# First version of a fused graph-attention and layer-norm kernel: hand-synchronised five-engine pipeline over row chunks with fp8 mask codes, plus a guarded general path

A Trainium2 kernel in raw Bass, reviewed for correctness before it was run.

## The reference

~~~python
import numpy as np
import jax
import jax.numpy as jnp
def _softmax(x, axis=-1):
    return jax.nn.softmax(x, axis=axis)
def _gelu(x):
    return jax.nn.gelu(x, approximate=True)
def _silu(x):
    return jax.nn.silu(x)
def _sigmoid(x):
    return jax.nn.sigmoid(x)
def _layernorm(x, axis=-1, eps=1e-05):
    m = jnp.mean(x, axis=axis, keepdims=True)
    v = jnp.var(x, axis=axis, keepdims=True)
    return (x - m) / jnp.sqrt(v + eps)
def _scatter_add(tgt, idx, src, axis=0):
    return tgt.at[idx].add(src)
def _segment_sum(src, seg, n):
    return jax.ops.segment_sum(src, seg, n)
kernel_name = 'mk_adj_resnorm_d1_adj_r2_8a946d'
def setup_inputs(seed: int=0):
    np.random.seed(seed)
    _w = jnp.asarray
    def _rec_inputs():
        import jax
        import jax.numpy as jnp
        _gk = jax.random.key(seed)
        x = -9.806e-05 + 1 * jax.random.normal(jax.random.fold_in(_gk, 1), (4096, 64), jnp.float32)
        _a = jax.random.bernoulli(jax.random.fold_in(_gk, 2), 0.00195312, (4096, 4096))
        adj = _a.astype(jnp.int32)
        return (x, adj)
    x, adj = _rec_inputs()
    def _L0_gnn_setup():
        import jax, jax.numpy as jnp
        import numpy as np
        N = 4096
        D = 64
        NEG_INF = -9000000000000000.0
        LEAKY_SLOPE = 0.01
        key = jax.random.key(seed)
        k1, k2, k3 = jax.random.split(key, 3)
        h = jax.random.normal(k1, (N, D), dtype=jnp.float32)
        adj = jax.random.randint(k2, (N, N), 0, 2, dtype=jnp.int32)
        bound = float(np.sqrt(6.0 / (2 * D + 1)))
        a = jax.random.uniform(k3, (2 * D, 1), dtype=jnp.float32, minval=-bound, maxval=bound)
        return {'h': h, 'adj': adj, 'a': a}
    _L0_gnn_all = _L0_gnn_setup()
    _L0_gnn_in = {k: v for k, v in _L0_gnn_all.items() if k in ('a',)}
    del _L0_gnn_all
    return {'x': x, 'adj': adj, 'L0_gnn_a': _L0_gnn_in['a']}
def reference(x, adj, L0_gnn_a):
    import jax
    import jax.numpy as jnp
    def _L0_gnn_ref(h, adj, a):
        import jax, jax.numpy as jnp
        import numpy as np
        N = 4096
        D = 64
        NEG_INF = -9000000000000000.0
        LEAKY_SLOPE = 0.01
        a1 = a[:D, 0]
        a2 = a[D:, 0]
        src = h @ a1
        dst = h @ a2
        e = src[:, None] + dst[None, :]
        e = jnp.where(e > 0, e, LEAKY_SLOPE * e)
        e = jnp.where(adj > 0, e, NEG_INF)
        attention = jax.nn.softmax(e, axis=1)
        h_prime = attention @ h
        return h_prime
    x = _layernorm(x + _L0_gnn_ref(x, adj, L0_gnn_a), axis=-1)
    return x
_drawn_inputs = setup_inputs
def setup_inputs(seed=0):
    import zlib
    import numpy as np
    out = dict(_drawn_inputs(seed))
    spreads = {}
    factors = {}
    for name, (base, spread) in spreads.items():
        noise = np.random.default_rng([zlib.crc32(name.encode()), seed]).standard_normal(out[name].shape)
        drawn = base * np.exp(spread * noise) if base else spread * noise
        out[name] = jnp.asarray(drawn.astype(out[name].dtype))
    for name, factor in factors.items():
        out[name] = (out[name] * factor).astype(out[name].dtype)
    return out
~~~

## The kernel

A first version; none has passed the check yet.

The kernel computes masked graph attention, the residual and the layer norm for 4096 nodes. It splits exp(leaky(s+d)) into a row factor and a column factor on each side of zero. Each adjacency block is transposed on the tensor engine and turned into a bf16 code whose two bytes are fp8 selectors, which then multiply hi/lo fp16 copies of the scaled features. Eight chunks of 512 rows run as a rotated software pipeline: slab loads, transposes two groups ahead, mask cleaning on ScalarE, thresholds and selection on VectorE, and the row epilogue mostly on GpSimd. A flag sends inputs outside the safe range to a slower exact path.

~~~python
from contextlib import ExitStack
import concourse.bass as bass
from concourse import mybir
import numpy as np
ALU = mybir.AluOpType
ACT = mybir.ActivationFunctionType
AX_X = mybir.AxisListType.X
F32 = mybir.dt.float32
F16 = mybir.dt.float16
BF16 = mybir.dt.bfloat16
FP8 = mybir.dt.float8e4
I32 = mybir.dt.int32
RMAX = bass.bass_isa.ReduceOp.max
P = 128
SLOPE = 0.01
NEG_INF = -9000000000000000.0
EPS = 1e-5
ABOVE = 1.0
ABOVE_BYTE = 1.875
BELOW = float(np.array([0x00B80000], np.uint32).view(np.float32)[0])
BELOW_BYTE = -1.0
G_SCALE = 2048.0
MAX_SPREAD = 9.0
MIN_X, MAX_X = 0.5, 16.0
def gat_layernorm(nc, x, adj, a, out):
    N, D = x.shape
    NB = N // P
    T = 4
    CR = T * P
    C = N // CR
    SLABS = 4
    SW = N // SLABS
    PAIR = 2
    GROUPS = NB // PAIR
    GPS = GROUPS // SLABS
    LAG = 2
    W = D + 1
    RB = 4
    COPY_AT = 5
    ROT = 13
    x_j = x.rearrange("(b p) d -> p b d", p=P)
    x_i = x.rearrange("(c p t) d -> p c (t d)", p=P, t=T)
    adj_i = adj.rearrange("(c p t) j -> c p t j", p=P, t=T)
    out_i = out.rearrange("(c p t) d -> c p (t d)", p=P, t=T)
    a_row = a.rearrange("(a n) o -> o a n", a=2)
    a_col = a.rearrange("(a n) o -> n (a o)", a=2)
    with ExitStack() as ctx:
        def sb(name, shape, dt):
            return ctx.enter_context(nc.sbuf_tensor(name, shape, dt))
        def pb(name, shape, dt):
            return ctx.enter_context(nc.psum_tensor(name, shape, dt))
        def sem(name):
            return ctx.enter_context(nc.semaphore(name))
        ring = sb("ring", [P, SLABS, T, SW], I32)
        ident = sb("ident", [P, P], F32)
        ones = sb("ones", [P, P], F32)
        xj = sb("xj", [P, NB, W], F32)
        xi = sb("xi", [P, C, T * D], F32)
        xt = sb("xt", [D, N], F32)
        a_rows = sb("a_rows", [P, 2, D], F32)
        a_cols = sb("a_cols", [D, 2], F32)
        a_rep = sb("a_rep", [D, 2, P], F32)
        d = sb("d", [P, NB], F32)
        s = sb("s", [P, NB], F32)
        nd = sb("nd", [P, NB], F32)
        stats = sb("stats", [P, 3], F32)
        top = sb("top", [P, 3], F32)
        bias = sb("bias", [P, 2], F32)
        spread = sb("spread", [P, 4], F32)
        flag = sb("flag", [P, 1], I32)
        e12 = sb("e12", [P, 2, NB], F32)
        u = sb("u", [P, 3, NB], F32)
        ff = sb("ff", [P, NB, 2], F32)
        g32 = sb("g32", [P, 2, NB, W], F32)
        g = sb("g", [P, 2, NB, 2, W], F16)
        tree = sb("tree", [P, NB // 2, W], F32)
        mean_row = sb("mean_row", [P, W], F32)
        s_all = sb("s_all", [P, C, CR], F32)
        thr = sb("thr", [P, 2, PAIR, CR], BF16)
        clean = sb("clean", [P, RB, PAIR, CR], BF16)
        code = sb("code", [P, RB, PAIR, CR], BF16)
        prod = code[:, :, :, :].rearrange("p r b i -> p (r b i)").bitcast(F32).rearrange("p (b d) -> p b d", d=D)
        prod_i = clean[:, :, :, :].rearrange("p r b i -> p (r b i)").bitcast(F32).rearrange("p (b d) -> p b d", d=D)
        sums = sb("sums", [P, T, 2, 2, W], F32)
        scaled = sb("scaled", [P, T, 2, 2, W], F32)
        planes = sb("planes", [P, T, 2, W], F32)
        total = sb("total", [P, T, W], F32)
        empty = sb("empty", [P, T], F32)
        fill = sb("fill", [P, T, W], F32)
        full = sb("full", [P, T, W], F32)
        rden = sb("rden", [P, T], F32)
        att = sb("att", [P, T, D], F32)
        z = sb("z", [P, T, D], F32)
        zsum = sb("zsum", [P, T], F32)
        mean = sb("mean", [P, T], F32)
        zc = sb("zc", [P, T, D], F32)
        sq = sb("sq", [P, T, D], F32)
        vsum = sb("vsum", [P, T], F32)
        var = sb("var", [P, T], F32)
        dev = sb("dev", [P, T], F32)
        rstd = sb("rstd", [P, T], F32)
        res = sb("res", [P, T, D], F32)
        gadj = ring[:, 0, :, :].rearrange("p t w -> p (t w)")
        gd = ring[:, 1, :, :].rearrange("p t w -> p (t w)").bitcast(F32)
        ge = ring[:, 2, :, :].rearrange("p t w -> p (t w)").bitcast(F32)
        gt = ring[:, 3, :, :].rearrange("p t w -> p (t w)").bitcast(F32)
        gx = sb("gx", [P, D], F32)
        gv = sb("gv", [P, 10], F32)
        gy = sb("gy", [P, 4, D], F32)
        pt = pb("pt", [P, 2, PAIR * CR], F32)
        acc = pb("acc", [P, T, 512], F32)
        xj_loaded = [sem(f"xj_loaded{q}") for q in range(4)]
        xi_loaded = sem("xi_loaded")
        a_loaded = sem("a_loaded")
        slab_loaded = [sem(f"slab_loaded{k}") for k in range(SLABS)]
        group_transposed = sem("group_transposed")
        mask_clean = sem("mask_clean")
        thr_ready = sem("thr_ready")
        code_ready = sem("code_ready")
        products_done = sem("products_done")
        sums_copied = sem("sums_copied")
        consts_ready = sem("consts_ready")
        ones_ready = sem("ones_ready")
        x_transposed = sem("x_transposed")
        xt_copied = sem("xt_copied")
        a_rep_ready = sem("a_rep_ready")
        s_summed = sem("s_summed")
        s_copied = sem("s_copied")
        dot_d = sem("dot_d")
        nd_ready = sem("nd_ready")
        stats_ready = sem("stats_ready")
        top_ready = sem("top_ready")
        bias_ready = sem("bias_ready")
        e_ready = sem("e_ready")
        e_scaled = sem("e_scaled")
        g32_ready = sem("g32_ready")
        ghi_ready = sem("ghi_ready")
        g_ready = sem("g_ready")
        flag_step = sem("flag_step")
        flag_ready = sem("flag_ready")
        prod_i_ready = sem("prod_i_ready")
        s_ready = sem("s_ready")
        u_step = sem("u_step")
        u_ready = sem("u_ready")
        f_ready = sem("f_ready")
        ff_ready = sem("ff_ready")
        tree_step = sem("tree_step")
        tree_ready = sem("tree_ready")
        mean_summed = sem("mean_summed")
        mean_ready = sem("mean_ready")
        pool_step = sem("pool_step")
        den_ready = sem("den_ready")
        rden_ready = sem("rden_ready")
        z_ready = sem("z_ready")
        zsum_ready = sem("zsum_ready")
        sq_ready = sem("sq_ready")
        vsum_ready = sem("vsum_ready")
        var_ready = sem("var_ready")
        dev_ready = sem("dev_ready")
        rstd_ready = sem("rstd_ready")
        res_ready = sem("res_ready")
        res_stored = sem("res_stored")
        sums_scaled = sem("sums_scaled")
        total_ready = sem("total_ready")
        gen_d = sem("gen_d")
        gen_d_copied = sem("gen_d_copied")
        gen_loaded = sem("gen_loaded")
        gen_step = sem("gen_step")
        gen_masked = sem("gen_masked")
        gen_weights = sem("gen_weights")
        gen_turned = sem("gen_turned")
        gen_copied = sem("gen_copied")
        gen_summed = sem("gen_summed")
        gen_var = sem("gen_var")
        gen_dev = sem("gen_dev")
        gen_res = sem("gen_res")
        gen_stored = sem("gen_stored")
        block = ctx.enter_context(nc.Block())
        def general(eng):
            eng.wait_ge(flag_ready, 1)
            return eng.If(eng.value_load(flag[0:1, 0:1], min_val=0, max_val=1) > 0)
        @block.sync
        def _(sp):
            for q in range(4):
                bq = NB // 4
                sp.dma_start(xj[:, q * bq:(q + 1) * bq, 0:D], x_j[:, q * bq:(q + 1) * bq, :]).then_inc(xj_loaded[q], 16)
            def load(c, k):
                sp.dma_start(ring[:, k, :, :], adj_i[c, :, :, k * SW:(k + 1) * SW]).then_inc(slab_loaded[k], 16)
            for k in range(SLABS):
                load(0, k)
            with sp.Fori(1, C) as c:
                for k in range(SLABS):
                    sp.wait_ge(group_transposed, c * GROUPS + ((k + 1) * GPS - GROUPS))
                    load(c, k)
            with general(sp):
                sp.wait_ge(group_transposed, C * GROUPS)
                sp.wait_ge(res_stored, C * 16)
                with sp.Fori(0, NB) as k:
                    sp.wait_ge(gen_stored, k * 16)
                    sp.dma_start(gadj, adj.rearrange("(k p) j -> k p j", p=P)[k]).then_inc(gen_loaded, 16)
                    sp.dma_start(gx[:, :], x.rearrange("(k p) d -> k p d", p=P)[k]).then_inc(gen_loaded, 16)
                    sp.wait_ge(gen_res, k + 1)
                    sp.dma_start(out.rearrange("(k p) d -> k p d", p=P)[k], gy[:, 3, :]).then_inc(gen_stored, 16)
                sp.wait_ge(gen_stored, NB * 16)
        @block.tensor
        def _(pe):
            def transposes(c, gr):
                n = c * GROUPS + gr
                k, col = gr // GPS, (gr % GPS) * PAIR * P
                if gr % GPS == 0:
                    pe.wait_ge(slab_loaded[k], (c + 1) * 16)
                if not (isinstance(n, int) and n < 2):
                    pe.wait_ge(mask_clean, n - 1)
                for b in range(PAIR):
                    for t in range(T):
                        last = nc.tensor.transpose(pt[:, gr % 2, b * CR + t * P:b * CR + (t + 1) * P],
                                                   ring[:, k, t, col + b * P:col + (b + 1) * P].bitcast(F32),
                                                   ident[:, :])
                last.then_inc(group_transposed, 1)
            def products(c, gr):
                n = c * GROUPS + gr
                pe.wait_ge(code_ready, n + 1)
                if gr == 0:
                    pe.wait_ge(sums_copied, c)
                for b in range(PAIR):
                    blk = gr * PAIR + b
                    for t in range(T):
                        both = code[:, gr % RB, b, t * P:(t + 1) * P].bitcast(FP8).rearrange("p (i h) -> p h i", h=2)
                        nc.tensor.matmul(acc[:, t, 0:2 * W], both[:, 1, :],
                                         g[:, 0, blk, :, :].rearrange("p h w -> p (h w)"),
                                         start=(blk == 0), stop=(blk == NB - 1), skip_group_check=True)
                        last = nc.tensor.matmul(acc[:, t, 2 * W:4 * W], both[:, 0, :],
                                                g[:, 1, blk, :, :].rearrange("p h w -> p (h w)"),
                                                start=False, stop=(blk == NB - 1), skip_group_check=True)
                last.then_inc(products_done, 1)
            pe.wait_ge(consts_ready, 3)
            for q in range(4):
                pe.wait_ge(xj_loaded[q], 16)
                for h in range(2):
                    for m in range(4):
                        b = q * 8 + h * 4 + m
                        bank = acc[0:D, q, m * P:(m + 1) * P] if h == 0 else \
                            pt[0:D, q // 2, (q % 2) * 512 + m * P:(q % 2) * 512 + (m + 1) * P]
                        last = nc.tensor.transpose(bank, xj[:, b, 0:D], ident[:, :])
                    last.then_inc(x_transposed, 1)
            pe.wait_ge(a_rep_ready, 1)
            for c in range(C):
                pe.wait_ge(xt_copied, c + 1)
                bank = acc[:, c // 2, :] if c % 2 == 0 else pt[:, c // 4, (c // 2 % 2) * 512:(c // 2 % 2 + 1) * 512]
                nc.tensor.matmul(bank, a_rep[:, 0, :],
                                 xt[:, c * CR:(c + 1) * CR].rearrange("n (p t) -> n t p", t=T),
                                 start=True, stop=True).then_inc(s_summed, 1)
            pe.wait_ge(tree_ready, 1)
            pe.wait_ge(s_copied, 1)
            nc.tensor.matmul(acc[:, 0, 0:W], ones[:, :], tree[:, 0, :], start=True, stop=True).then_inc(mean_summed, 1)
            pe.wait_ge(s_copied, C)
            for gr in range(LAG):
                transposes(0, gr)
            pe.wait_ge(mean_ready, 1)
            pe.wait_ge(g_ready, 2)
            def chunk(c, more):
                for gr in range(GROUPS):
                    if gr + LAG < GROUPS:
                        transposes(c, gr + LAG)
                    elif more:
                        transposes(c + 1, gr + LAG - GROUPS)
                    products(c, gr)
            with pe.Fori(0, C - 1) as c:
                chunk(c, True)
            chunk(C - 1, False)
            with general(pe):
                pe.wait_ge(sums_copied, C)
                for q in range(8):
                    if q >= 1:
                        pe.wait_ge(gen_d_copied, q)
                    nc.tensor.matmul(acc[:, 0, :], a_rep[:, 1, :], xt[:, q * 512:(q + 1) * 512],
                                     start=True, stop=True).then_inc(gen_d, 1)
                pe.wait_ge(gen_d_copied, 8)
                with pe.Fori(0, NB) as k:
                    pe.wait_ge(gen_weights, k + 1)
                    for h in range(2):
                        pe.wait_ge(gen_copied, k * 2 + h)
                        for m in range(16):
                            last = nc.tensor.transpose(pt[:, m // 8, (m % 8) * P:(m % 8 + 1) * P],
                                                       ge[:, (h * 16 + m) * P:(h * 16 + m + 1) * P], ident[:, :])
                        last.then_inc(gen_turned, 1)
                    pe.wait_ge(gen_copied, k * 2 + 2)
                    for b in range(NB):
                        last = nc.tensor.matmul(acc[:, 0, 0:D], gt[:, b * P:(b + 1) * P], xj[:, b, 0:D],
                                                start=(b == 0), stop=(b == NB - 1))
                    last.then_inc(gen_summed, 1)
        @block.scalar
        def _(act):
            with nc.allow_non_contiguous_dma(reason="256 bytes of a"):
                act.dma_start(a_cols[:, :], a_col).then_inc(a_loaded, 16)
            act.dma_start(a_rows[:, :, :], a_row.to_broadcast([P, 2, D])).then_inc(a_loaded, 16)
            act.dma_start(xi[:, :, :], x_i).then_inc(xi_loaded, 16)
            for c in range(C):
                act.wait_ge(x_transposed, c + 1)
                bank = acc[0:D, c // 2, :] if c % 2 == 0 else \
                    pt[0:D, c // 4, (c // 2 % 2) * 512:(c // 2 % 2 + 1) * 512]
                nc.scalar.copy(xt[:, c * CR:(c + 1) * CR], bank).then_inc(xt_copied, 1)
            act.wait_ge(bias_ready, 2)
            nc.scalar.activation(e12[:, 0, :], d[:, :], ACT.Exp, bias=bias[:, 0:1], scale=1.0).then_inc(e_ready, 1)
            nc.scalar.activation(e12[:, 1, :], d[:, :], ACT.Exp, bias=bias[:, 1:2], scale=SLOPE).then_inc(e_ready, 1)
            for c in range(C):
                act.wait_ge(s_summed, c + 1)
                bank = acc[:, c // 2, :] if c % 2 == 0 else pt[:, c // 4, (c // 2 % 2) * 512:(c // 2 % 2 + 1) * 512]
                nc.scalar.copy(s_all[:, c, :], bank).then_inc(s_copied, 1)
            for w in range(2):
                act.wait_ge(g32_ready, w + 1)
                nc.scalar.copy(g[:, w, :, 0, :], g32[:, w, :, :]).then_inc(ghi_ready, 1)
            act.wait_ge(mean_summed, 1)
            nc.scalar.copy(mean_row[:, :], acc[:, 0, 0:W]).then_inc(mean_ready, 1)
            act.wait_ge(u_ready, 2)
            nc.scalar.activation(u[:, 0, :], u[:, 1, :], ACT.Exp, scale=1.0 - SLOPE).then_inc(f_ready, 1)
            act.wait_ge(f_ready, 1)
            nc.scalar.mul(ff[:, :, 0], u[:, 0, :], 1.0 / ABOVE_BYTE).then_inc(ff_ready, 1)
            nc.scalar.activation(u[:, 1, :], u[:, 2, :], ACT.Exp, scale=SLOPE - 1.0).then_inc(f_ready, 1)
            act.wait_ge(f_ready, 2)
            nc.scalar.mul(ff[:, :, 1], u[:, 1, :], 1.0 / BELOW_BYTE).then_inc(ff_ready, 1)
            def clean_mask(c, gr):
                n = c * GROUPS + gr
                act.wait_ge(group_transposed, n + 1)
                if not (isinstance(n, int) and n < RB):
                    act.wait_ge(code_ready, n + (1 - RB))
                nc.scalar.activation(clean[:, gr % RB, :, :].rearrange("p b i -> p (b i)"),
                                     pt[:, gr % 2, :].bitcast(I32), ACT.Relu).then_inc(mask_clean, 1)
            def copy_sums(c):
                act.wait_ge(products_done, (c + 1) * GROUPS)
                act.wait_ge(sums_scaled, c)
                nc.scalar.copy(sums[:, :, :, :, :].rearrange("p t a h w -> p t (a h w)"),
                               acc[:, :, 0:4 * W]).then_inc(sums_copied, 1)
            def deviation(c):
                act.wait_ge(var_ready, c + 1)
                nc.scalar.activation(dev[:, :], var[:, :], ACT.Sqrt).then_inc(dev_ready, 1)
            for gr in range(ROT):
                clean_mask(0, gr)
            with act.Fori(0, C - 1) as c:
                for gr in range(ROT, GROUPS):
                    clean_mask(c, gr)
                for gr in range(ROT):
                    clean_mask(c + 1, gr)
                    if gr == COPY_AT:
                        copy_sums(c)
                    if gr == ROT - 1:
                        deviation(c)
            for gr in range(ROT, GROUPS):
                clean_mask(C - 1, gr)
            copy_sums(C - 1)
            deviation(C - 1)
            with general(act):
                with act.Fori(0, NB) as k:
                    act.wait_ge(gen_masked, k + 1)
                    nc.scalar.activation(ge, ge, ACT.Exp, bias=gv[:, 2:3], scale=1.0,
                                         accum_out=gv[:, 3:4]).then_inc(gen_weights, 1)
                    act.wait_ge(gen_var, k + 1)
                    nc.scalar.activation(gv[:, 8:9], gv[:, 7:8], ACT.Sqrt).then_inc(gen_dev, 1)
        @block.vector
        def _(dve):
            def threshold(c, gr):
                for b in range(PAIR):
                    blk = gr * PAIR + b
                    nc.vector.tensor_scalar(thr[:, gr % 2, b, :], s_all[:, c, :], nd[:, blk:blk + 1], BELOW,
                                            ALU.is_gt, ALU.max).then_inc(thr_ready, 1)
            def select(c, gr):
                n = c * GROUPS + gr
                dve.wait_ge(thr_ready, (n + 1) * PAIR)
                dve.wait_ge(mask_clean, n + 1)
                if not (isinstance(n, int) and n < RB):
                    dve.wait_ge(products_done, n + (1 - RB))
                nc.vector.tensor_tensor(code[:, gr % RB, :, :], clean[:, gr % RB, :, :], thr[:, gr % 2, :, :],
                                        ALU.min).then_inc(code_ready, 1)
            dve.wait_ge(consts_ready, 3)
            dve.wait_ge(a_loaded, 32)
            for w in range(2):
                last = nc.vector.tensor_copy(a_rep[:, w, :], a_cols[:, w:w + 1].to_broadcast([D, P]))
            last.then_inc(a_rep_ready, 1)
            for q in range(4):
                dve.wait_ge(xj_loaded[q], 16)
            nc.vector.tensor_tensor(prod[:, :, :], xj[:, :, 0:D],
                                    a_rows[:, 1:2, :].to_broadcast([P, NB, D]), ALU.mult).then_inc(dot_d, 1)
            nc.vector.tensor_reduce(stats[:, 2:3], xj[:, :, 0:D], mybir.AxisListType.XY, ALU.max,
                                    apply_absolute_value=True)
            dve.wait_ge(dot_d, 1)
            nc.vector.tensor_reduce(d[:, :], prod[:, :, :], AX_X, ALU.add).then_inc(dot_d, 1)
            dve.wait_ge(dot_d, 2)
            nc.vector.tensor_scalar(nd[:, :], d[:, :], -1.0, None, ALU.mult).then_inc(nd_ready, 1)
            nc.vector.tensor_reduce(stats[:, 0:1], d[:, :], AX_X, ALU.max)
            dve.wait_ge(nd_ready, 1)
            nc.vector.tensor_reduce(stats[:, 1:2], nd[:, :], AX_X, ALU.max).then_inc(stats_ready, 1)
            dve.wait_ge(top_ready, 1)
            nc.vector.tensor_scalar(bias[:, 0:1], top[:, 0:1], -1.0, None, ALU.mult).then_inc(bias_ready, 1)
            nc.vector.tensor_scalar(bias[:, 1:2], top[:, 0:1], -SLOPE, None, ALU.mult).then_inc(bias_ready, 1)
            dve.wait_ge(e_ready, 2)
            nc.vector.tensor_scalar(e12[:, :, :], e12[:, :, :], G_SCALE, None, ALU.mult).then_inc(e_scaled, 1)
            dve.wait_ge(e_scaled, 1)
            for w in range(2):
                nc.vector.tensor_tensor(g32[:, w, :, :], xj[:, :, :],
                                        e12[:, w, :].unsqueeze(2).to_broadcast([P, NB, W]),
                                        ALU.mult).then_inc(g32_ready, 1)
            for w in range(2):
                dve.wait_ge(ghi_ready, w + 1)
                nc.vector.tensor_tensor(g[:, w, :, 1, :], g32[:, w, :, :], g[:, w, :, 0, :],
                                        ALU.subtract).then_inc(g_ready, 1)
            dve.wait_ge(prod_i_ready, 1)
            nc.vector.tensor_reduce(s[:, :], prod_i[:, :, :], AX_X, ALU.add).then_inc(s_ready, 1)
            dve.wait_ge(s_ready, 1)
            nc.vector.tensor_scalar(u[:, 0, :], s[:, :], top[:, 0:1], None, ALU.add).then_inc(u_step, 1)
            dve.wait_ge(u_step, 1)
            nc.vector.tensor_scalar(u[:, 1, :], u[:, 0, :], 0.0, None, ALU.min).then_inc(u_ready, 1)
            nc.vector.tensor_scalar(u[:, 2, :], u[:, 0, :], 0.0, None, ALU.max).then_inc(u_ready, 1)
            nc.vector.tensor_scalar(spread[:, 0:1], top[:, 0:1], top[:, 1:2], MAX_SPREAD, ALU.add,
                                    ALU.is_le).then_inc(flag_step, 1)
            nc.vector.tensor_scalar(spread[:, 1:2], top[:, 2:3], MIN_X, None, ALU.is_ge).then_inc(flag_step, 1)
            dve.wait_ge(flag_step, 2)
            nc.vector.scalar_tensor_tensor(out=spread[:, 2:3], in0=top[:, 2:3], scalar=MAX_X, in1=spread[:, 1:2],
                                           op0=ALU.is_le, op1=ALU.mult).then_inc(flag_step, 1)
            dve.wait_ge(flag_step, 3)
            nc.vector.tensor_tensor(spread[:, 3:4], spread[:, 0:1], spread[:, 2:3], ALU.mult).then_inc(flag_step, 1)
            dve.wait_ge(flag_step, 4)
            nc.vector.tensor_scalar(flag[:, :], spread[:, 3:4], -1.0, 1.0, ALU.mult, ALU.add).then_inc(flag_ready, 1)
            def recip_den(c):
                dve.wait_ge(den_ready, c + 1)
                nc.vector.reciprocal(rden[:, :], full[:, :, D]).then_inc(rden_ready, 1)
            def sum_z(c):
                dve.wait_ge(z_ready, c + 1)
                nc.vector.tensor_reduce(zsum[:, :], z[:, :, :], AX_X, ALU.add).then_inc(zsum_ready, 1)
            def sum_sq(c):
                dve.wait_ge(sq_ready, c + 1)
                nc.vector.tensor_reduce(vsum[:, :], sq[:, :, :], AX_X, ALU.add).then_inc(vsum_ready, 1)
            def recip_dev(c):
                dve.wait_ge(dev_ready, c + 1)
                nc.vector.reciprocal(rstd[:, :], dev[:, :]).then_inc(rstd_ready, 1)
            dve.wait_ge(s_copied, 1)
            threshold(0, 0)
            for gr in range(ROT):
                if gr == 0:
                    dve.wait_ge(s_copied, C)
                threshold(0, gr + 1)
                select(0, gr)
            with dve.Fori(0, C - 1) as c:
                for gr in range(ROT, GROUPS):
                    threshold(c, gr + 1) if gr + 1 < GROUPS else threshold(c + 1, 0)
                    select(c, gr)
                for gr in range(ROT):
                    if gr == COPY_AT + 3:
                        recip_den(c)
                    if gr == COPY_AT + 4:
                        sum_z(c)
                    if gr == COPY_AT + 6:
                        sum_sq(c)
                    threshold(c + 1, gr + 1)
                    select(c + 1, gr)
                recip_dev(c)
            for gr in range(ROT, GROUPS):
                if gr + 1 < GROUPS:
                    threshold(C - 1, gr + 1)
                select(C - 1, gr)
            recip_den(C - 1)
            sum_z(C - 1)
            sum_sq(C - 1)
            recip_dev(C - 1)
            with general(dve):
                chain = [0]
                for q in range(8):
                    dve.wait_ge(gen_d, q + 1)
                    nc.vector.tensor_copy(gd[:, q * 512:(q + 1) * 512], acc[:, 0, :]).then_inc(gen_d_copied, 1)
                dve.wait_ge(gen_d_copied, 8)
                STEPS = 16
                with dve.Fori(0, NB) as k:
                    def link(ins):
                        chain[0] += 1
                        ins.then_inc(gen_step, 1)
                        dve.wait_ge(gen_step, k * STEPS + chain[0])
                    dve.wait_ge(gen_loaded, (k + 1) * 32)
                    link(nc.vector.tensor_tensor(gy[:, 0, :], gx[:, :], a_rows[:, 0, :], ALU.mult))
                    link(nc.vector.tensor_reduce(gv[:, 0:1], gy[:, 0, :], AX_X, ALU.add))
                    link(nc.vector.tensor_scalar(gt, gd, gv[:, 0:1], None, ALU.add))
                    link(nc.vector.scalar_tensor_tensor(out=ge, in0=gt, scalar=SLOPE, in1=gt,
                                                        op0=ALU.mult, op1=ALU.max))
                    link(nc.vector.scalar_tensor_tensor(out=gt, in0=gadj, scalar=0.0, in1=ge,
                                                        op0=ALU.is_gt, op1=ALU.mult))
                    link(nc.vector.tensor_scalar(ge, gadj, 0.0, -1.0, ALU.is_gt, ALU.add))
                    link(nc.vector.scalar_tensor_tensor(out=ge, in0=ge, scalar=-NEG_INF, in1=gt,
                                                        op0=ALU.mult, op1=ALU.add))
                    link(nc.vector.tensor_reduce(gv[:, 1:2], ge, AX_X, ALU.max))
                    nc.vector.tensor_scalar(gv[:, 2:3], gv[:, 1:2], -1.0, None, ALU.mult).then_inc(gen_masked, 1)
                    for h in range(2):
                        dve.wait_ge(gen_turned, k * 2 + h + 1)
                        nc.vector.tensor_copy(gt[:, h * 2048:(h + 1) * 2048],
                                              pt[:, :, :].rearrange("p a w -> p (a w)")).then_inc(gen_copied, 1)
                    dve.wait_ge(gen_summed, k + 1)
                    link(nc.vector.reciprocal(gv[:, 4:5], gv[:, 3:4]))
                    link(nc.vector.scalar_tensor_tensor(out=gy[:, 1, :], in0=acc[:, 0, 0:D], scalar=gv[:, 4:5],
                                                        in1=gx[:, :], op0=ALU.mult, op1=ALU.add))
                    link(nc.vector.tensor_reduce(gv[:, 5:6], gy[:, 1, :], AX_X, ALU.add))
                    link(nc.vector.tensor_scalar(gv[:, 6:7], gv[:, 5:6], -1.0 / D, None, ALU.mult))
                    link(nc.vector.tensor_scalar(gy[:, 2, :], gy[:, 1, :], gv[:, 6:7], None, ALU.add))
                    link(nc.vector.tensor_tensor(gy[:, 0, :], gy[:, 2, :], gy[:, 2, :], ALU.mult))
                    link(nc.vector.tensor_reduce(gv[:, 5:6], gy[:, 0, :], AX_X, ALU.add))
                    nc.vector.tensor_scalar(gv[:, 7:8], gv[:, 5:6], 1.0 / D, EPS, ALU.mult,
                                            ALU.add).then_inc(gen_var, 1)
                    dve.wait_ge(gen_dev, k + 1)
                    link(nc.vector.reciprocal(gv[:, 9:10], gv[:, 8:9]))
                    nc.vector.tensor_scalar(gy[:, 3, :], gy[:, 2, :], gv[:, 9:10], None, ALU.mult).then_inc(gen_res, 1)
                    assert chain[0] == STEPS
        @block.gpsimd
        def _(pool):
            nc.gpsimd.memset(ident[:, :], 0.0).then_inc(ones_ready, 1)
            nc.gpsimd.memset(xj[:, :, D:W], 1.0).then_inc(consts_ready, 1)
            pool.wait_ge(ones_ready, 1)
            nc.gpsimd.affine_select(out=ident[:, :], in_=ident[:, :], compare_op=ALU.not_equal, fill=1.0, base=0,
                                    pattern=[[-1, P]], channel_multiplier=1).then_inc(consts_ready, 1)
            nc.gpsimd.memset(ones[:, :], 1.0).then_inc(consts_ready, 1)
            for q in range(4):
                pool.wait_ge(xj_loaded[q], 16)
            pool.wait_ge(consts_ready, 3)
            half = NB // 2
            nc.gpsimd.tensor_tensor(tree[:, :, :], xj[:, 0:half, :], xj[:, half:NB, :], ALU.add).then_inc(tree_step, 1)
            pool.wait_ge(stats_ready, 1)
            nc.gpsimd.partition_all_reduce(top[:, :], stats[:, :], P, RMAX).then_inc(top_ready, 1)
            steps = 1
            while half > 1:
                half //= 2
                pool.wait_ge(tree_step, steps)
                ins = nc.gpsimd.tensor_tensor(tree[:, 0:half, :], tree[:, 0:half, :], tree[:, half:2 * half, :],
                                              ALU.add)
                ins.then_inc(tree_step if half > 1 else tree_ready, 1)
                steps += 1
            pool.wait_ge(xi_loaded, 16)
            pool.wait_ge(a_loaded, 32)
            nc.gpsimd.tensor_tensor(prod_i[:, :, :], xi[:, :, :].rearrange("p c (t d) -> p (c t) d", t=T),
                                    a_rows[:, 0:1, :].to_broadcast([P, NB, D]), ALU.mult).then_inc(prod_i_ready, 1)
            pool.wait_ge(ff_ready, 2)
            pool.wait_ge(mean_ready, 1)
            STEPS = 8
            with pool.Fori(0, C) as c:
                chain = [0]
                def link(ins):
                    chain[0] += 1
                    ins.then_inc(pool_step, 1)
                    pool.wait_ge(pool_step, c * STEPS + chain[0])
                pool.wait_ge(sums_copied, c + 1)
                nc.gpsimd.tensor_tensor(scaled[:, :, :, :, :].rearrange("p t a h w -> p t a (h w)"),
                                        sums[:, :, :, :, :].rearrange("p t a h w -> p t a (h w)"),
                                        ff[:, bass.ds(c * T, T), :].unsqueeze(3).to_broadcast([P, T, 2, 2 * W]),
                                        ALU.mult).then_inc(sums_scaled, 1)
                pool.wait_ge(sums_scaled, c + 1)
                link(nc.gpsimd.tensor_tensor(planes[:, :, :, :].rearrange("p t h w -> p t (h w)"),
                                             scaled[:, :, 0, :, :].rearrange("p t h w -> p t (h w)"),
                                             scaled[:, :, 1, :, :].rearrange("p t h w -> p t (h w)"), ALU.add))
                link(nc.gpsimd.tensor_tensor(total[:, :, :], planes[:, :, 0, :], planes[:, :, 1, :], ALU.add))
                link(nc.gpsimd.tensor_scalar(empty[:, :], total[:, :, D], 0.0, None, ALU.is_equal))
                link(nc.gpsimd.tensor_tensor(fill[:, :, :], mean_row[:, :].unsqueeze(1).to_broadcast([P, T, W]),
                                             empty[:, :].unsqueeze(2).to_broadcast([P, T, W]), ALU.mult))
                nc.gpsimd.tensor_tensor(full[:, :, :], total[:, :, :], fill[:, :, :], ALU.add).then_inc(den_ready, 1)
                pool.wait_ge(den_ready, c + 1)
                pool.wait_ge(rden_ready, c + 1)
                link(nc.gpsimd.tensor_tensor(att[:, :, :], full[:, :, 0:D],
                                             rden[:, :].unsqueeze(2).to_broadcast([P, T, D]), ALU.mult))
                nc.gpsimd.tensor_tensor(z[:, :, :], att[:, :, :],
                                        xi[:, c, :].rearrange("p (t d) -> p t d", t=T), ALU.add).then_inc(z_ready, 1)
                pool.wait_ge(zsum_ready, c + 1)
                link(nc.gpsimd.tensor_scalar(mean[:, :], zsum[:, :], 1.0 / D, None, ALU.mult))
                link(nc.gpsimd.tensor_tensor(zc[:, :, :], z[:, :, :],
                                             mean[:, :].unsqueeze(2).to_broadcast([P, T, D]), ALU.subtract))
                nc.gpsimd.tensor_tensor(sq[:, :, :], zc[:, :, :], zc[:, :, :], ALU.mult).then_inc(sq_ready, 1)
                pool.wait_ge(vsum_ready, c + 1)
                nc.gpsimd.tensor_scalar(var[:, :], vsum[:, :], 1.0 / D, EPS, ALU.mult, ALU.add).then_inc(var_ready, 1)
                pool.wait_ge(rstd_ready, c + 1)
                pool.wait_ge(res_stored, c * 16)
                link(nc.gpsimd.tensor_tensor(res[:, :, :], zc[:, :, :],
                                             rstd[:, :].unsqueeze(2).to_broadcast([P, T, D]), ALU.mult))
                pool.dma_start(out_i[c], res[:, :, :].rearrange("p t d -> p (t d)")).then_inc(res_stored, 16)
                assert chain[0] == STEPS
            pool.wait_ge(res_stored, C * 16)
def kernel(x, adj, L0_gnn_a):
    import numpy as _np
    import concourse.bacc as _bacc
    from concourse import mybir as _mybir
    from concourse.bass_utils import run_bass_kernel_spmd as _run
    nc = _bacc.Bacc("TRN2", target_bir_lowering=False, num_devices=1)
    arrays, args = {}, []
    for name, value in (("x", x), ("adj", adj), ("a", L0_gnn_a)):
        value = _np.ascontiguousarray(value)
        arrays[f"in_{name}"] = value
        args.append(nc.dram_tensor(f"in_{name}", value.shape, _mybir.dt.from_np(value.dtype),
                                   kind="ExternalInput").ap())
    out = nc.dram_tensor("out_0", tuple(x.shape), _mybir.dt.float32, kind="ExternalOutput").ap()
    gat_layernorm(nc, *args, out)
    result = _run(nc, [arrays], core_ids=[0])
    return result.results[0]["out_0"]
~~~

## The check

The check is the build for the chip, then a run in the instruction-level simulator with its race detector on. The run must end, and the outputs must be finite and agree with the reference within bounds. The ways it can end:

A. it passes
B. a data race: two accesses to the same memory (SBUF, PSUM or DRAM) that nothing orders, a PSUM bank conflict among them
C. a semaphore race: a wait that different increments can meet, or an increment or clear that is not ordered with a wait and can change what the wait sees
D. deadlock or hang: instructions wait on each other for ever, whether the build finds the cycle, the simulator stops, or the run times out
E. NaN or inf turns up in an output or on the way
F. wrong values: finite, but they differ from the reference by more than the check allows
G. a read of memory that was never written or still holds another tile's data, or an access out of bounds
H. the build refuses the kernel: no space, an operand or instruction that the hardware rules do not allow, or a check of the builder such as low-precision accumulation
I. the chip stops the program with an error

## The review, before the run

**Sizes.** C=8, GROUPS=16, GPS=4, W=65. SBUF comes to about 193 KiB per partition. `pt` and `acc` take four PSUM banks each, so all eight are used. `prod` and `prod_i` exactly fill `code` and `clean` (8192 bytes).

**Numerics.** 1.0 in bf16 is 0x3F80: the high byte is 1.875 in fp8 and the low byte is -0. `BELOW` is 0x00B8: the low byte is -1.0 and the high byte is 0. Both match `ABOVE_BYTE` and `BELOW_BYTE`. The row factors with `u = s + max d` are right. fp16 stays below 16·2048 = 32768. Empty rows get `mean_row` with denominator 4096, as in the reference. The spread of `d` should be near 7, so the flag is 0 and the general path is skipped.

**PSUM flags.** Per bank, only the first matmul of block 0 has `start`. The second half uses `start=False` on cleared bits and so overwrites. By the Trainium skill's PSUM page this sharing of a bank is sound.

**Prologue.**
- Bank c is transposed into, copied (`xt_copied`), refilled by the s matmul, then copied again (`s_copied`). Each step has its wait.
- The mean matmul waits `s_copied >= 1`, and the products wait `mean_ready`.
- The alias of `clean` is ordered through `prod_i_ready`, `s_ready` and `u_ready`.
- The alias of `code` is ordered by `dot_d`.
- The tree adds wait on `tree_step` 1 to 4 correctly.

**Rings.**
- Slab reuse waits `(c-1)*16 + (k+1)*4` transposes, and each slab has its own semaphore.
- `pt` slots wait `mask_clean >= n-1`.
- `clean` waits `code_ready >= n-3`, and `code` waits `products_done >= n-3`.
- A `thr` slot is rewritten right after the `select` that read it, on the same in-order engine. The read after write is covered by `thr_ready`.
- The a_rep and stats writes rely on in-order VectorE completion behind the last increment.

**Hand-over of `acc` between chunks: the least trusted place.** There is one `acc`. PE guards its reuse in `products` with `if gr == 0: pe.wait_ge(sums_copied, c)`. ScalarE gives that increment in `copy_sums(c)`, which it issues only at `if gr == COPY_AT`, after `clean_mask(c + 1, 5)`.

Follow chunk 0 into chunk 1:
- PE ends chunk 0 with transposes (1,0) and (1,1), since `LAG = 2`.
- It starts chunk 1 with transposes (1,2). These wait `mask_clean >= 17`, which `clean_mask(1,0)` meets. `group_transposed` becomes 19.
- Next is `products(1,0)`, which waits `sums_copied >= 1`.
- ScalarE cleans (1,0), (1,1) and (1,2), needing `group_transposed` 17, 18 and 19.
- `clean_mask(1,3)` needs 20. That is transposes (1,3), which PE issues at gr=1, after `products(1,0)`.
- `copy_sums(0)`, the only source of `sums_copied` 1, stands behind `clean_mask(1,3)`, (1,4) and (1,5).

PE waits for ScalarE and ScalarE waits for PE. Both streams are in program order, and nothing else increments either semaphore. The pull-ahead of weight loads described on the skill's TensorE page does not move transposes past a wait. VectorE stops at `mask_clean`, GpSimd at `sums_copied >= 1`, and SP at the next slab's `group_transposed`.

The position is safe only if every clean ahead of the copy uses transposes that precede `products(c+1,0)`. That means groups 0 to 2, so `COPY_AT` must be at most `LAG`; it is 5. A second accumulator would also remove the cycle, but `pt` and `acc` already fill PSUM.

**Earlier failures.** Build risks are the fp8-by-fp16 matmul, the 3-D moving operand for s, and int32 operands in the unused path. None contradicts a rule on the pages. No unordered pair was found in the prologue or chunk 0.

Chances: A 2%, B 4%, C 1%, D 86%, E 1%, F 1%, G 1%, H 4%, I 0%.

Forecast: D

## The result

The version failed with a data race.

~~~text
RaceCondition: Single-core race (core 0)
WRITE(thr) without proper synchronization with prior op READ(thr) which is DVE instruction #29, but this WRITE is only synchronized with DVE instructions through #26.
Prior Instruction I-1497 : DVE TensorTensor wait:S[mask_clean]>=1 out=[dt.bfloat16@code_set:[[4096, 128], [1, 1024]]] in=[dt.bfloat16@clean_set:[[4096, 128], [1, 1024]], dt.bfloat16@thr_set:[[2048, 128], [1, 1024]]] op=AluOpType.min  update:S[code_ready]++1
Current Instruction I-1498 : DVE TensorScalarPtr out=[dt.bfloat16@thr_set:[[2048, 128], [1, 512]]] in=[dt.float32@s_all_set:[[4096, 128], [1, 512]], dt.float32@nd_set+4:[[32, 128], [1, 1]], 0.000000000000000000000000000000000000016897731293070383] op0=AluOpType.is_gt reverse0=False op1=AluOpType.max reverse1=False apply_transpose=False is_tensor_scalar_addr=False is_scalar_tensor_tensor=False is_tensor_tensor_scan=False negate_second_output=False  update:S[thr_ready]++1
~~~

## The repair

A later version passed the same check. Against the failing version:

~~~diff
--- before.py
+++ after.py
@@ -36,7 +36,7 @@
     LAG = 2
     W = D + 1
     RB = 4
-    COPY_AT = 5
+    COPY_AT = LAG - 1
     ROT = 13
     x_j = x.rearrange("(b p) d -> p b d", p=P)
     x_i = x.rearrange("(c p t) d -> p c (t d)", p=P, t=T)
@@ -76,7 +76,7 @@
         tree = sb("tree", [P, NB // 2, W], F32)
         mean_row = sb("mean_row", [P, W], F32)
         s_all = sb("s_all", [P, C, CR], F32)
-        thr = sb("thr", [P, 2, PAIR, CR], BF16)
+        thr = sb("thr", [P, RB, PAIR, CR], BF16)
         clean = sb("clean", [P, RB, PAIR, CR], BF16)
         code = sb("code", [P, RB, PAIR, CR], BF16)
         prod = code[:, :, :, :].rearrange("p r b i -> p (r b i)").bitcast(F32).rearrange("p (b d) -> p b d", d=D)
@@ -86,8 +86,8 @@
         planes = sb("planes", [P, T, 2, W], F32)
         total = sb("total", [P, T, W], F32)
         empty = sb("empty", [P, T], F32)
-        fill = sb("fill", [P, T, W], F32)
-        full = sb("full", [P, T, W], F32)
+        fill = sb("fill", [P, T, D], F32)
+        full = sb("full", [P, T, D], F32)
         rden = sb("rden", [P, T], F32)
         att = sb("att", [P, T, D], F32)
         z = sb("z", [P, T, D], F32)
@@ -96,7 +96,9 @@
         zc = sb("zc", [P, T, D], F32)
         sq = sb("sq", [P, T, D], F32)
         vsum = sb("vsum", [P, T], F32)
-        var = sb("var", [P, T], F32)
+        den = sb("den", [P, T], F32)
+        eps = sb("eps", [P, 1], F32)
+        inv_d = sb("inv_d", [P, T], F32)
         dev = sb("dev", [P, T], F32)
         rstd = sb("rstd", [P, T], F32)
         res = sb("res", [P, T, D], F32)
@@ -155,7 +157,6 @@
         zsum_ready = sem("zsum_ready")
         sq_ready = sem("sq_ready")
         vsum_ready = sem("vsum_ready")
-        var_ready = sem("var_ready")
         dev_ready = sem("dev_ready")
         rstd_ready = sem("rstd_ready")
         res_ready = sem("res_ready")
@@ -204,7 +205,7 @@
                 sp.wait_ge(gen_stored, NB * 16)
         @block.tensor
         def _(pe):
-            def transposes(c, gr):
+            def transposes(c, gr, then=None):
                 n = c * GROUPS + gr
                 k, col = gr // GPS, (gr % GPS) * PAIR * P
                 if gr % GPS == 0:
@@ -213,15 +214,17 @@
                     pe.wait_ge(mask_clean, n - 1)
                 for b in range(PAIR):
                     for t in range(T):
+                        if then and b == PAIR - 1 and t == T - 1:
+                            products_wait(*then)
                         last = nc.tensor.transpose(pt[:, gr % 2, b * CR + t * P:b * CR + (t + 1) * P],
                                                    ring[:, k, t, col + b * P:col + (b + 1) * P].bitcast(F32),
                                                    ident[:, :])
                 last.then_inc(group_transposed, 1)
-            def products(c, gr):
-                n = c * GROUPS + gr
-                pe.wait_ge(code_ready, n + 1)
+            def products_wait(c, gr):
+                pe.wait_ge(code_ready, c * GROUPS + gr + 1)
                 if gr == 0:
                     pe.wait_ge(sums_copied, c)
+            def products(c, gr):
                 for b in range(PAIR):
                     blk = gr * PAIR + b
                     for t in range(T):
@@ -233,7 +236,7 @@
                                                 g[:, 1, blk, :, :].rearrange("p h w -> p (h w)"),
                                                 start=False, stop=(blk == NB - 1), skip_group_check=True)
                 last.then_inc(products_done, 1)
-            pe.wait_ge(consts_ready, 3)
+            pe.wait_ge(consts_ready, 5)
             for q in range(4):
                 pe.wait_ge(xj_loaded[q], 16)
                 for h in range(2):
@@ -261,9 +264,11 @@
             def chunk(c, more):
                 for gr in range(GROUPS):
                     if gr + LAG < GROUPS:
-                        transposes(c, gr + LAG)
+                        transposes(c, gr + LAG, (c, gr))
                     elif more:
-                        transposes(c + 1, gr + LAG - GROUPS)
+                        transposes(c + 1, gr + LAG - GROUPS, (c, gr))
+                    else:
+                        products_wait(c, gr)
                     products(c, gr)
             with pe.Fori(0, C - 1) as c:
                 chunk(c, True)
@@ -332,8 +337,9 @@
                 nc.scalar.copy(sums[:, :, :, :, :].rearrange("p t a h w -> p t (a h w)"),
                                acc[:, :, 0:4 * W]).then_inc(sums_copied, 1)
             def deviation(c):
-                act.wait_ge(var_ready, c + 1)
-                nc.scalar.activation(dev[:, :], var[:, :], ACT.Sqrt).then_inc(dev_ready, 1)
+                act.wait_ge(vsum_ready, c + 1)
+                nc.scalar.activation(dev[:, :], vsum[:, :], ACT.Sqrt, bias=eps[:, :], scale=1.0 / D)\
+                    .then_inc(dev_ready, 1)
             for gr in range(ROT):
                 clean_mask(0, gr)
             with act.Fori(0, C - 1) as c:
@@ -359,9 +365,12 @@
         @block.vector
         def _(dve):
             def threshold(c, gr):
+                n = c * GROUPS + gr
+                if not (isinstance(n, int) and n < RB):
+                    dve.wait_ge(code_ready, n + (1 - RB))
                 for b in range(PAIR):
                     blk = gr * PAIR + b
-                    nc.vector.tensor_scalar(thr[:, gr % 2, b, :], s_all[:, c, :], nd[:, blk:blk + 1], BELOW,
+                    nc.vector.tensor_scalar(thr[:, gr % RB, b, :], s_all[:, c, :], nd[:, blk:blk + 1], BELOW,
                                             ALU.is_gt, ALU.max).then_inc(thr_ready, 1)
             def select(c, gr):
                 n = c * GROUPS + gr
@@ -369,9 +378,9 @@
                 dve.wait_ge(mask_clean, n + 1)
                 if not (isinstance(n, int) and n < RB):
                     dve.wait_ge(products_done, n + (1 - RB))
-                nc.vector.tensor_tensor(code[:, gr % RB, :, :], clean[:, gr % RB, :, :], thr[:, gr % 2, :, :],
+                nc.vector.tensor_tensor(code[:, gr % RB, :, :], clean[:, gr % RB, :, :], thr[:, gr % RB, :, :],
                                         ALU.min).then_inc(code_ready, 1)
-            dve.wait_ge(consts_ready, 3)
+            dve.wait_ge(consts_ready, 5)
             dve.wait_ge(a_loaded, 32)
             for w in range(2):
                 last = nc.vector.tensor_copy(a_rep[:, w, :], a_cols[:, w:w + 1].to_broadcast([D, P]))
@@ -421,8 +430,13 @@
             dve.wait_ge(flag_step, 4)
             nc.vector.tensor_scalar(flag[:, :], spread[:, 3:4], -1.0, 1.0, ALU.mult, ALU.add).then_inc(flag_ready, 1)
             def recip_den(c):
-                dve.wait_ge(den_ready, c + 1)
-                nc.vector.reciprocal(rden[:, :], full[:, :, D]).then_inc(rden_ready, 1)
+                dve.wait_ge(total_ready, c + 1)
+                nc.vector.tensor_scalar(empty[:, :], total[:, :, D], 0.0, None, ALU.is_equal).then_inc(den_ready, 1)
+                dve.wait_ge(den_ready, c * 2 + 1)
+                nc.vector.scalar_tensor_tensor(out=den[:, :], in0=empty[:, :], scalar=float(N), in1=total[:, :, D],
+                                               op0=ALU.mult, op1=ALU.add).then_inc(den_ready, 1)
+                dve.wait_ge(den_ready, c * 2 + 2)
+                nc.vector.reciprocal(rden[:, :], den[:, :]).then_inc(rden_ready, 1)
             def sum_z(c):
                 dve.wait_ge(z_ready, c + 1)
                 nc.vector.tensor_reduce(zsum[:, :], z[:, :, :], AX_X, ALU.add).then_inc(zsum_ready, 1)
@@ -444,11 +458,11 @@
                     threshold(c, gr + 1) if gr + 1 < GROUPS else threshold(c + 1, 0)
                     select(c, gr)
                 for gr in range(ROT):
-                    if gr == COPY_AT + 3:
+                    if gr == 5:
                         recip_den(c)
-                    if gr == COPY_AT + 4:
+                    if gr == 7:
                         sum_z(c)
-                    if gr == COPY_AT + 6:
+                    if gr == 9:
                         sum_sq(c)
                     threshold(c + 1, gr + 1)
                     select(c + 1, gr)
@@ -513,9 +527,11 @@
             nc.gpsimd.affine_select(out=ident[:, :], in_=ident[:, :], compare_op=ALU.not_equal, fill=1.0, base=0,
                                     pattern=[[-1, P]], channel_multiplier=1).then_inc(consts_ready, 1)
             nc.gpsimd.memset(ones[:, :], 1.0).then_inc(consts_ready, 1)
+            nc.gpsimd.memset(eps[:, :], EPS).then_inc(consts_ready, 1)
+            nc.gpsimd.memset(inv_d[:, :], 1.0 / D).then_inc(consts_ready, 1)
             for q in range(4):
                 pool.wait_ge(xj_loaded[q], 16)
-            pool.wait_ge(consts_ready, 3)
+            pool.wait_ge(consts_ready, 5)
             half = NB // 2
             nc.gpsimd.tensor_tensor(tree[:, :, :], xj[:, 0:half, :], xj[:, half:NB, :], ALU.add).then_inc(tree_step, 1)
             pool.wait_ge(stats_ready, 1)
@@ -534,7 +550,7 @@
                                     a_rows[:, 0:1, :].to_broadcast([P, NB, D]), ALU.mult).then_inc(prod_i_ready, 1)
             pool.wait_ge(ff_ready, 2)
             pool.wait_ge(mean_ready, 1)
-            STEPS = 8
+            STEPS = 7
             with pool.Fori(0, C) as c:
                 chain = [0]
                 def link(ins):
@@ -550,24 +566,22 @@
                 link(nc.gpsimd.tensor_tensor(planes[:, :, :, :].rearrange("p t h w -> p t (h w)"),
                                              scaled[:, :, 0, :, :].rearrange("p t h w -> p t (h w)"),
                                              scaled[:, :, 1, :, :].rearrange("p t h w -> p t (h w)"), ALU.add))
-                link(nc.gpsimd.tensor_tensor(total[:, :, :], planes[:, :, 0, :], planes[:, :, 1, :], ALU.add))
-                link(nc.gpsimd.tensor_scalar(empty[:, :], total[:, :, D], 0.0, None, ALU.is_equal))
-                link(nc.gpsimd.tensor_tensor(fill[:, :, :], mean_row[:, :].unsqueeze(1).to_broadcast([P, T, W]),
-                                             empty[:, :].unsqueeze(2).to_broadcast([P, T, W]), ALU.mult))
-                nc.gpsimd.tensor_tensor(full[:, :, :], total[:, :, :], fill[:, :, :], ALU.add).then_inc(den_ready, 1)
-                pool.wait_ge(den_ready, c + 1)
+                nc.gpsimd.tensor_tensor(total[:, :, :], planes[:, :, 0, :], planes[:, :, 1, :],
+                                        ALU.add).then_inc(total_ready, 1)
                 pool.wait_ge(rden_ready, c + 1)
-                link(nc.gpsimd.tensor_tensor(att[:, :, :], full[:, :, 0:D],
+                link(nc.gpsimd.tensor_tensor(fill[:, :, :], mean_row[:, 0:D].unsqueeze(1).to_broadcast([P, T, D]),
+                                             empty[:, :].unsqueeze(2).to_broadcast([P, T, D]), ALU.mult))
+                link(nc.gpsimd.tensor_tensor(full[:, :, :], total[:, :, 0:D], fill[:, :, :], ALU.add))
+                link(nc.gpsimd.tensor_tensor(att[:, :, :], full[:, :, :],
                                              rden[:, :].unsqueeze(2).to_broadcast([P, T, D]), ALU.mult))
                 nc.gpsimd.tensor_tensor(z[:, :, :], att[:, :, :],
-                                        xi[:, c, :].rearrange("p (t d) -> p t d", t=T), ALU.add).then_inc(z_ready, 1)
+                                        xi[:, bass.ds(c, 1), :].rearrange("p c (t d) -> p (c t) d", t=T),
+                                        ALU.add).then_inc(z_ready, 1)
                 pool.wait_ge(zsum_ready, c + 1)
-                link(nc.gpsimd.tensor_scalar(mean[:, :], zsum[:, :], 1.0 / D, None, ALU.mult))
+                link(nc.gpsimd.tensor_tensor(mean[:, :], zsum[:, :], inv_d[:, :], ALU.mult))
                 link(nc.gpsimd.tensor_tensor(zc[:, :, :], z[:, :, :],
                                              mean[:, :].unsqueeze(2).to_broadcast([P, T, D]), ALU.subtract))
                 nc.gpsimd.tensor_tensor(sq[:, :, :], zc[:, :, :], zc[:, :, :], ALU.mult).then_inc(sq_ready, 1)
-                pool.wait_ge(vsum_ready, c + 1)
-                nc.gpsimd.tensor_scalar(var[:, :], vsum[:, :], 1.0 / D, EPS, ALU.mult, ALU.add).then_inc(var_ready, 1)
                 pool.wait_ge(rstd_ready, c + 1)
                 pool.wait_ge(res_stored, c * 16)
                 link(nc.gpsimd.tensor_tensor(res[:, :, :], zc[:, :, :],
~~~

## Which parts matter

Each of these was run through the same check:

- only the part of the repair at lines 39 to 90 (from `COPY_AT = 5`) of the failing version: was refused by the build ("IndexError: index 64 for dimension 2 is out of range [0, 64) for [128, 4, 64]. Note bass does not support negative indexing. /   line 591, in kernel: gat_layernorm(nc, *args, out) /   line 359, in gat_layernorm: @block.vector")
- the repair without its part at lines 39 to 90 (from `COPY_AT = 5`) of the failing version: was refused by the build ("IndexError: index 2 for dimension 1 is out of range [0, 2) for [128, 2, 2, 512]. Note bass does not support negative indexing. /   line 605, in kernel: gat_layernorm(nc, *args, out) /   line 365, in gat_layernorm: @block.vector")
- the repair without its part at lines 372 to 451 (from `nc.vector.tensor_tensor(code[:, gr % RB, :, :], clean[:, gr % RB, :, :`) of the failing version: was refused by the build ("IndexError: index 64 for dimension 2 is out of range [0, 64) for [128, 4, 64]. Note bass does not support negative indexing. /   line 600, in kernel: gat_layernorm(nc, *args, out) /   line 365, in gat_layernorm: @block.vector")

## Why

The fault is the reuse of a `thr` slot on VectorE. `thr` has two slots, chosen by `gr % 2`. In the prologue VectorE issues `threshold(0, 0)`, then `threshold(0, 1)`, `select(0, 0)`, `threshold(0, 2)`. The last writes slot 2 % 2 = 0, which `select(0, 0)` has just read. Nothing between them waits for that `select`: `threshold` contains no wait, and VectorE never waits on `code_ready`.

The numbers fit exactly. The VectorE instructions before `threshold(0, 0)` number 24.
- `threshold(0, 0)` is #25 and #26.
- `threshold(0, 1)` is #27 and #28.
- `select(0, 0)` is #29, the reported read. It waits `mask_clean >= 1`, as printed.
- The next instruction, #30, is the first write of `threshold(0, 2)`. Its column is `blk` = 4, which agrees with `nd_set+4`.

The last wait on VectorE's own work before #30 is `dve.wait_ge(thr_ready, (n + 1) * PAIR)` with n = 0. That is two increments, given by #25 and #26. Hence "only synchronized with DVE instructions through #26". Program order on VectorE alone did not count as ordering for the detector here.

The repair changes two things here. `thr` gets `RB` = 4 slots, indexed `gr % RB`. `threshold` now waits `code_ready >= n + (1 - RB)`, which is n-3 increments, so `select` of group n-4, the previous reader of that slot, has completed. This is a real order, not a silenced check.

By the message's arithmetic either kind of change might do alone, though the new wait as printed would not: its count is fitted to four slots, and it is skipped for n below `RB`. With two slots, a wait for `code_ready >= n - 1` from n = 2 on would cover #29. With four slots and no new wait, the `thr_ready >= 6` wait of `select(0, 2)` reaches #31 before the slot returns. Neither was run.

The runs of parts do not isolate the cause. All three were refused by the build with index errors. Two come from `full` losing column 64 while `full[:, :, D]` remained. One comes from indexing a two-slot `thr` with `gr % RB`. They show only that declarations and uses must change together.

`COPY_AT = LAG - 1` concerns a different fault, later in the run. In code order on PE, `products(1, 0)` waits `sums_copied >= 1` before transposes (1,3) are issued. On ScalarE, `clean_mask(1, 3)` waits for those transposes and stands before `copy_sums(0)`, the only source of that increment. PE thus waits for ScalarE and ScalarE for PE. By reading this is a deadlock, but the race stopped the run in chunk 0, so it was not run.

The repair also moves the product waits in front of the last transpose of the group two ahead. After that move the copy must follow group 1 at the latest, which matches `LAG - 1`.

The changed epilogue (`den`, `eps`, `inv_d`, `empty` on VectorE, the variance folded into the Sqrt), the `consts_ready` counts and `bass.ds(c, 1)` do not touch `thr`. Whether any of them was needed to pass is not settled.

## On a chip

Nothing shown settles harm from this write after a read. The Trainium skill's "VectorE: DVE Perf Modes" page measures stale data on VectorE only for a read after a write with no semaphore, and says the drain between operations is not a data-visibility fence. The later cycle through `sums_copied` would, by the code, hang a chip as well (not run).

## The review in hindsight

The review looked at the right line and closed it too early: "A `thr` slot is rewritten right after the `select` that read it, on the same in-order engine." It took issue order on one engine as enough and then concluded "No unordered pair was found in the prologue or chunk 0." It gave B 4%.

The kernel itself argued against that. It waits on its own engine's results in many places: `dve.wait_ge(thr_ready, (n + 1) * PAIR)` guards the read after the write on this very buffer, and `e_scaled`, `u_step` and `flag_step` do the same elsewhere. The opposite direction on `thr` has no such wait. Counting what `thr_ready >= 2` covers, the two writes of `threshold(0, 0)`, shows before any run that `select(0, 0)` is uncovered when slot 0 is rewritten.

The deadlock trace from `COPY_AT` agrees with the code, and the repair moves that constant. It lies in chunk 1, however, and the race in chunk 0 comes first. The deadlock was a second fault that the run never reached, so the letter was wrong.

## What to carry to other kernels

In hand-synchronised code, check every ring slot in both directions, even when the writer and the reader are the same engine. Find the waits before the rewrite that reach back to the reader's engine, directly or through another engine, and count which instruction they prove complete: here they stopped at #26 while the reader was #29. Finding one certain fault late in a run does not clear the earlier trips, because the first failure decides what the tool reports.
